# A change to a kernel

A Trainium2 kernel in raw Bass. Each change is traced through the code before it is run; then its result is given, and at the end why.

## The inputs

From the reference program:

~~~python
kernel_name = 'mk_gnn_resnorm_d1_gnn_r8_6d634c'
_drawn_inputs = setup_inputs
def setup_inputs(seed: int=0):
    np.random.seed(seed)
    _w = jnp.asarray
    def _rec_inputs():
        import jax
        import jax.numpy as jnp
        _gk = jax.random.key(seed)
        x = -0.000202 + 1 * jax.random.normal(jax.random.fold_in(_gk, 1), (12500, 64), jnp.float32)
        src = jax.random.randint(jax.random.fold_in(_gk, 2), (400000,), 0, 12500, jnp.int32)
        dst = jnp.minimum((12500 * jax.random.uniform(jax.random.fold_in(_gk, 3), (400000,)) ** 2.0).astype(jnp.int32), 99999)
        _o = jnp.argsort(dst, stable=True)
        src = src[_o]
        dst = dst[_o]
        edge_attr_64 = -8.47137e-05 + 0.99988 * jax.random.normal(jax.random.fold_in(_gk, 11), (400000, 64), jnp.float32)
        return (x, src, dst, edge_attr_64)
    x, src, dst, edge_attr_64 = _rec_inputs()
    def _L0_gnn_setup():
        import jax, jax.numpy as jnp
        import numpy as np
        D = 64
        N_ATOMS = 12500
        N_BONDS = 187500
        def _gated_mlp(x, W1, b1, W2, b2, G1, g1, G2, g2):
            h = jax.nn.silu(x @ W1 + b1)
            h = jax.nn.silu(h @ W2 + b2)
            g = jax.nn.silu(x @ G1 + g1)
            g = jax.nn.sigmoid(g @ G2 + g2)
            return h * g
        key = jax.random.key(seed)
        ks = jax.random.split(key, 8)
        s = 1.0 / np.sqrt(D)
        return {'atom_features': jax.random.normal(ks[0], (N_ATOMS, D), jnp.float32), 'bond_features': jax.random.normal(ks[1], (N_BONDS, D), jnp.float32), 'W1': jax.random.normal(ks[2], (D, D), jnp.float32) * s, 'b1': jnp.zeros((D,), jnp.float32), 'W2': jax.random.normal(ks[3], (D, D), jnp.float32) * s, 'b2': jnp.zeros((D,), jnp.float32), 'G1': jax.random.normal(ks[4], (D, D), jnp.float32) * s, 'g1': jnp.zeros((D,), jnp.float32), 'G2': jax.random.normal(ks[5], (D, D), jnp.float32) * s, 'g2': jnp.zeros((D,), jnp.float32), 'bond_atom_indices': jax.random.randint(ks[6], (N_BONDS, 2), 0, N_ATOMS, jnp.int32)}
    _L0_gnn_all = _L0_gnn_setup()
    _L0_gnn_in = {k: v for k, v in _L0_gnn_all.items() if k in ('W1', 'b1', 'W2', 'b2', 'G1', 'g1', 'G2', 'g2')}
    del _L0_gnn_all
    return {'x': x, 'src': src, 'dst': dst, 'edge_attr_64': edge_attr_64, 'L0_gnn_W1': _L0_gnn_in['W1'], 'L0_gnn_b1': _L0_gnn_in['b1'], 'L0_gnn_W2': _L0_gnn_in['W2'], 'L0_gnn_b2': _L0_gnn_in['b2'], 'L0_gnn_G1': _L0_gnn_in['G1'], 'L0_gnn_g1': _L0_gnn_in['g1'], 'L0_gnn_G2': _L0_gnn_in['G2'], 'L0_gnn_g2': _L0_gnn_in['g2']}
def setup_inputs(seed=0):
    import zlib
    import numpy as np
    out = dict(_drawn_inputs(seed))
    spreads = {'L0_gnn_b1': (0.0, 0.1),
     'L0_gnn_b2': (0.0, 0.1),
     'L0_gnn_g1': (0.0, 0.327),
     'L0_gnn_g2': (0.0, 0.1)}
    factors = {}
    for name, (base, spread) in spreads.items():
        noise = np.random.default_rng([zlib.crc32(name.encode()), seed]).standard_normal(out[name].shape)
        drawn = base * np.exp(spread * noise) if base else spread * noise
        out[name] = jnp.asarray(drawn.astype(out[name].dtype))
    for name, factor in factors.items():
        out[name] = (out[name] * factor).astype(out[name].dtype)
    return out
~~~

## The kernel

This version passes the check below.

~~~python
import numpy as np
import concourse.bass as bass
from concourse import mybir
from contextlib import ExitStack
P = 128
D = 64
NODES = 12500
EDGES = 400000
TILE = 128
TILES = 4
HALF = TILE * TILES
CHUNK = 2 * HALF
BODY = 4
CHUNKS = -(-EDGES // (CHUNK * BODY)) * BODY
HALVES = 2 * CHUNKS
WINDOW = 48
BLOCKS = -(-NODES // P)
NODES_PAD = BLOCKS * P
SUM_COLS = -(-NODES_PAD // WINDOW) * WINDOW
LEAD = 2
SLOTS = 4
ZEROS = SUM_COLS // 3, SUM_COLS * 2 // 3
WINDOWS = SUM_COLS // WINDOW
LAST_BASE = SUM_COLS - WINDOW
FINAL = 7
FINALS = BLOCKS // FINAL
DIRECT = 2
EPS = 1e-5
assert (FINAL + 1) * D <= HALF
assert FINALS * FINAL == BLOCKS and CHUNKS % BODY == 0 and CHUNKS <= HALF
assert BLOCKS == CHUNKS // BODY
def build(nc, x_nodes, x_edges, dst_firsts, dst_tiles, first_weights, second_weights, b_first, b_second, out):
    fp32, bf16, i32 = mybir.dt.float32, mybir.dt.bfloat16, mybir.dt.int32
    ALU, ACT, AX = mybir.AluOpType, mybir.ActivationFunctionType, mybir.AxisListType
    def exists(c):
        return not isinstance(c, int) or 0 <= c < CHUNKS
    def wait(eng, sem, value):
        if not isinstance(value, int) or value > 0:
            eng.wait_ge(sem, value)
    def pipeline(eng, step):
        for s in range(-LEAD, BODY):
            step(0, s)
        with eng.Fori(1, CHUNKS // BODY - 1) as j:
            for s in range(BODY):
                step(j, s)
        for s in range(BODY + LEAD):
            step(CHUNKS // BODY - 1, s)
    with ExitStack() as ctx:
        def sb(name, shape, dt=fp32):
            return ctx.enter_context(nc.sbuf_tensor(name, shape, dt))
        def ps(name, shape):
            return ctx.enter_context(nc.psum_tensor(name, shape, fp32))
        def sem(name):
            return ctx.enter_context(nc.semaphore(name))
        w1g1 = sb("w1g1", [P, P])
        w2g2 = sb("w2g2", [P, D])
        b1g1 = sb("b1g1", [P, 1])
        bias_in = sb("bias_in", [P, D])
        bias_two = sb("bias_two", [P, 2, D])
        bias_rest = sb("bias_rest", [P, 2, D])
        bias_mid = sb("bias_mid", [P, D], bf16)
        bias_rows = sb("bias_rows", [P, D], bf16)
        bias_ones = sb("bias_ones", [P, D], bf16)
        warm_rows = sb("warm_rows", [P, P], bf16)
        iota = sb("iota", [P, WINDOW])
        fold = sb("fold", [P, D])
        x_in = [sb(f"x_in{s}", [P, HALF]) for s in range(SLOTS)]
        hidden = [sb(f"hidden{s}", [P, 2, HALF]) for s in range(2)]
        silu = [sb(f"silu{s}", [P, 2 * TILES, D]) for s in range(2)]
        gate = [sb(f"gate{s}", [P, 2 * TILES, D]) for s in range(2)]
        msg = [sb(f"msg{s}", [P, 2 * TILES, D]) for s in range(2)]
        onehot = [sb(f"onehot{s}", [P, 2 * TILES, WINDOW]) for s in range(2)]
        dst_t = sb("dst_t", [P, CHUNKS, 2 * TILES], i32)
        dst_first = sb("dst_first", [P, CHUNKS], i32)
        base = sb("base", [P, CHUNKS])
        dst_starts = sb("dst_starts", [1, 2, CHUNKS], i32)
        starts = sb("starts", [1, 2, CHUNKS], i32)
        rel_ends = sb("rel_ends", [P, 2, CHUNKS])
        above = sb("above", [P, CHUNKS])
        outside = sb("outside", [P, HALF], bf16)
        chunk_outside = sb("chunk_outside", [1, CHUNKS], i32)
        most_outside = sb("most_outside", [1, 1], i32)
        rel = sb("rel", [P, CHUNKS, 2 * TILES])
        target = sb("target", [P, 1, 2 * TILES])
        staged = [sb(f"staged{s}", [P, 2, WINDOW]) for s in range(2)]
        sums = sb("sums", [P, SUM_COLS])
        x_t = sb("x_t", [D, P])
        fours = sb("fours", [D, 1])
        y = sb("y", [P, BLOCKS, D])
        sq = [sb(f"sq{s}", [P, FINAL, D]) for s in range(2)]
        stat = sb("stat", [P, 3, BLOCKS])
        eps = sb("eps", [P, 1])
        warm = sb("warm", [1, 1])
        p_first = [ps(f"p_first{s}", [P, 2, HALF]) for s in range(2)]
        p_second = [ps(f"p_second{s}", [P, 2, 2 * TILES, D]) for s in range(2)]
        w1_in, w2_in, b1_in = sem("w1_in"), sem("w2_in"), sem("b1_in")
        x_loaded = [sem(f"x_loaded{s}") for s in range(SLOTS)]
        dst_t_in = sem("dst_t_in")
        firsts_in, starts_in, base_ready, starts_ready = sem("firsts_in"), sem("starts_in"), sem("base_ready"), sem("starts_ready")
        fours_ready, x_t_in, x_scaled, x_added = sem("fours_ready"), sem("x_t_in"), sem("x_scaled"), sem("x_added")
        eps_ready = sem("eps_ready")
        iota_ready, consts = sem("iota_ready"), sem("consts")
        warm_rows_ready, bias_ones_ready, bias_step = sem("warm_rows_ready"), sem("bias_ones_ready"), sem("bias_step")
        first_begun, second_begun, seg_begun = sem("first_begun"), sem("second_begun"), sem("seg_begun")
        sums_zero, sums_third_zero = sem("sums_zero"), sem("sums_third_zero")
        rel_ready, rel_ended = sem("rel_ready"), sem("rel_ended")
        outside_step, outside_counted = sem("outside_step"), sem("outside_counted")
        chunk_outside_ready, most_ready = sem("chunk_outside_ready"), sem("most_ready")
        first_done, hidden_ready = sem("first_done"), sem("hidden_ready")
        second_done, silu_ready, gate_ready = sem("second_done"), sem("silu_ready"), sem("gate_ready")
        onehot_ready, msg_ready = sem("onehot_ready"), sem("msg_ready")
        biased, bias_two_in, bias_in_ready, second_warm = (sem("biased"), sem("bias_two_in"), sem("bias_in_ready"),
                                                           sem("second_warm"))
        w_biased = sem("sweep_biased")
        seg_done, sums_staged, sums_added = sem("seg_done"), sem("sums_staged"), sem("sums_added")
        w_x, w_first = sem("sweep_x"), sem("sweep_first")
        w_hidden, w_second, w_silu, w_gate = sem("sweep_hidden"), sem("sweep_second"), sem("sweep_silu"), sem("sweep_gate")
        w_msg, w_half = sem("sweep_msg"), sem("sweep_half")
        w_target, w_onehot, w_seg, w_added = sem("sweep_target"), sem("sweep_onehot"), sem("sweep_seg"), sem("sweep_added")
        swept = sem("swept")
        fold_done, y_copied = sem("fold_done"), sem("y_copied")
        squared, summed, std_ready, rstd_ready = sem("squared"), sem("summed"), sem("std_ready"), sem("rstd_ready")
        normed, direct_normed = sem("normed"), sem("direct_normed")
        stored = sem("stored")
        def folded(f):
            banks = [p[:, o, :, :].rearrange("p t d -> p (t d)") for p in p_second for o in range(2)]
            banks += [p[:, o, :] for p in p_first for o in range(2)]
            return banks[f % 8][:, 0:FINAL * D]
        def is_direct(f):
            return f % DIRECT == 1
        def directs(f):
            return sum(is_direct(g) for g in range(f + 1))
        def copies(f):
            return f + 1 - directs(f)
        def sweep(eng, chunk_work, sems, before=None, after=None, settle=None, finish=None):
            eng.wait_ge(most_ready, 1)
            most = eng.value_load(most_outside[0:1, 0:1])
            def work():
                if before:
                    before()
                eng.wait_ge(chunk_outside_ready, 1)
                with eng.Fori(0, CHUNKS) as c:
                    wide = eng.value_load(chunk_outside[0:1, bass.ds(c, 1)])
                    with eng.If(wide > 0):
                        chunk_work(c)
                    with eng.Else():
                        settle(c) if settle else eng.drain()
                        for sem, by in sems:
                            eng.sem_inc(sem, by)
                if after:
                    after()
            if finish:
                with eng.If(most < 1):
                    finish()
                with eng.Else():
                    work()
                    finish()
            else:
                with eng.If(most > 0):
                    work()
        def norm(eng, f, source, normed):
            cols = slice(f * FINAL, (f + 1) * FINAL)
            eng.tensor_tensor(y[:, cols, :], source,
                              stat[:, 2, cols].rearrange("p (b o) -> p b o", o=1).broadcast_to([P, FINAL, D]),
                              ALU.mult).then_inc(normed, 1)
        block = ctx.enter_context(nc.Block())
        @block.sync
        def _(sp):
            def load_x(j, s):
                sp.dma_start(x_in[s][:, :], x_edges[:, bass.ds(j * SLOTS + s, 1), :].rearrange("p a n -> p (a n)"))\
                  .then_inc(x_loaded[s], 16)
            def load_dst_t(j):
                part = bass.ds(j * BODY, BODY)
                sp.dma_start(dst_t[:, part, :], dst_tiles[:, part, :]).then_inc(dst_t_in, 16)
            def load_nodes(b):
                sp.dma_start(x_t[:, :], x_nodes[:, bass.ds(b, 1), :].rearrange("d a n -> d (a n)")).then_inc(x_t_in, 16)
            load_x(0, 0)
            load_x(0, 1)
            load_dst_t(0)
            for h in range(2):
                sp.dma_start(dst_first[D * h:D * h + D, :], dst_firsts[h:h + 1].rearrange("o c -> (o c)")
                             .partition_broadcast(D)).then_inc(firsts_in, 16)
            sp.dma_start(dst_starts[:, :, :].rearrange("p h c -> p (h c)"), dst_firsts.rearrange("(o h) c -> o (h c)", o=1))\
              .then_inc(starts_in, 16)
            load_x(0, 2)
            load_x(0, 3)
            load_dst_t(1)
            for j in range(1, 3):
                for s in range(SLOTS):
                    sp.wait_ge(first_done, (j - 1) * SLOTS + s + 1)
                    load_x(j, s)
                wait(sp, x_added, j - 1)
                load_nodes(j - 1)
                load_dst_t(j + 1)
            with sp.Fori(3, CHUNKS // SLOTS - 1) as j:
                for s in range(SLOTS):
                    sp.wait_ge(first_done, j * SLOTS + (s + 1 - SLOTS))
                    load_x(j, s)
                sp.wait_ge(x_added, j - 1)
                load_nodes(j - 1)
                load_dst_t(j + 1)
            for s in range(SLOTS):
                sp.wait_ge(first_done, CHUNKS - 2 * SLOTS + s + 1)
                load_x(CHUNKS // SLOTS - 1, s)
            for b in range(BLOCKS - 2, BLOCKS):
                sp.wait_ge(x_added, b)
                load_nodes(b)
            def chunk_work(c):
                sp.wait_ge(w_added, c * WINDOWS + 1)
                sp.dma_start(x_in[0][:, :], x_edges[:, bass.ds(c, 1), :].rearrange("p a n -> p (a n)"))\
                  .then_inc(w_x, 16)
            def before():
                sp.wait_ge(sums_added, HALVES)
                sp.sem_inc(w_x, 16)
            sweep(sp, chunk_work, [(w_x, 16)], before, settle=lambda c: sp.wait_ge(w_x, c * 16 + 16))
            for f in range(FINALS):
                if is_direct(f):
                    sp.wait_ge(direct_normed, directs(f))
                else:
                    sp.wait_ge(normed, copies(f))
                sp.dma_start(out[:, f * FINAL:(f + 1) * FINAL, :], y[:, f * FINAL:(f + 1) * FINAL, :])\
                  .then_inc(stored, 16)
            sp.wait_ge(stored, 16 * FINALS)
        @block.gpsimd
        def _(pool):
            pool.memset(warm_rows[:, :], 1.0).then_inc(warm_rows_ready, 1)
            pool.memset(bias_ones[:, :], 0.0).then_inc(bias_ones_ready, 1)
            pool.wait_ge(bias_ones_ready, 1)
            for k, rows in enumerate((slice(0, 1), slice(32, 34), slice(D, D + 1), slice(D + 32, D + 34))):
                pool.memset(bias_ones[rows, :], 1.0).then_inc(bias_ones_ready, 1)
                pool.wait_ge(bias_ones_ready, k + 2)
            pool.memset(fours[:, :], 4.0).then_inc(fours_ready, 1)
            pool.memset(eps[:, :], 4 * EPS).then_inc(eps_ready, 1)
            pool.iota(iota[:, :], [[1, WINDOW]], base=0, channel_multiplier=0,
                      allow_small_or_imprecise_dtypes=True).then_inc(iota_ready, 1)
            pool.memset(sums[:, ZEROS[0]:ZEROS[1]], 0.0).then_inc(sums_zero, 1)
            pool.wait_ge(bias_two_in, 16)
            pool.wait_ge(sums_zero, 1)
            for h in range(2):
                rows = slice(D * h, D * h + D)
                pool.tensor_copy(bias_in[rows, :], bias_two[rows, h, :]).then_inc(bias_in_ready, 1)
            pool.wait_ge(bias_in_ready, 2)
            pool.tensor_copy(bias_rows[:, :], bias_in[:, :]).then_inc(bias_step, 1)
            pool.wait_ge(bias_step, 1)
            pool.tensor_tensor(bias_rest[:, 0, :], bias_in[:, :], bias_rows[:, :], ALU.subtract).then_inc(bias_step, 1)
            pool.wait_ge(bias_step, 2)
            pool.tensor_copy(bias_mid[:, :], bias_rest[:, 0, :]).then_inc(bias_step, 1)
            pool.wait_ge(bias_step, 3)
            pool.tensor_tensor(bias_rest[:, 1, :], bias_rest[:, 0, :], bias_mid[:, :], ALU.subtract).then_inc(bias_step, 1)
            pool.wait_ge(bias_step, 4)
            for h in range(2):
                k = D * h + 32
                pool.tensor_copy(bias_rows[k:k + 32, :], bias_rest[k:k + 32, 1, :]).then_inc(bias_step, 1)
                pool.wait_ge(bias_step, 5 + 2 * h)
                pool.tensor_copy(bias_rows[k:k + 1, :], bias_mid[k:k + 1, :]).then_inc(bias_step, 1)
                pool.wait_ge(bias_step, 6 + 2 * h)
            pool.wait_ge(starts_in, 16)
            pool.tensor_scalar(starts[:, :, :], dst_starts[:, :, :], 0.0, float(LAST_BASE), ALU.max, ALU.min)\
                .then_inc(starts_ready, 1)
            pool.memset(sums[:, ZEROS[1]:], 0.0).then_inc(sums_zero, 1)
            def window_starts(c):
                return nc.values_load_multi_w_load_instructions(
                    starts[0:1, :, bass.ds(c, 1)].rearrange("p h o -> p (h o)"), engines=[mybir.EngineType.Pool],
                    min_val=0, max_val=LAST_BASE,
                    skip_runtime_bounds_check_because="bases() clamps every start on the chip")[1]
            def add_nodes(b):
                pool.wait_ge(x_t_in, b * 16 + 16)
                pool.tensor_tensor(x_t[:, :], x_t[:, :], fours[:, :].broadcast_to([D, P]), ALU.mult).then_inc(x_scaled, 1)
                cols = bass.ds(b * P, P)
                pool.wait_ge(x_scaled, b + 1)
                pool.wait_ge(sums_added, b * (2 * BODY) + 4)
                pool.tensor_tensor(sums[0:D, cols], sums[0:D, cols], x_t[:, :], ALU.add).then_inc(x_added, 1)
            def add(b, s):
                c = b * BODY + s
                at = window_starts(c)
                pool.wait_ge(sums_staged, c + 1)
                for h in range(2):
                    if s == 2 and h == 0:
                        pool.wait_ge(x_added, b + 1)
                    wait(pool, sums_added, c * 2 + h)
                    pool.tensor_tensor(sums[:, bass.ds(at[h], WINDOW)], sums[:, bass.ds(at[h], WINDOW)],
                                       staged[s % 2][:, h, :], ALU.add).then_inc(sums_added, 1)
                if s == 1:
                    add_nodes(b)
            pool.wait_ge(sums_zero, 2)
            pool.wait_ge(sums_third_zero, 1)
            pool.wait_ge(fours_ready, 1)
            pool.wait_ge(starts_ready, 1)
            for s in range(BODY):
                add(0, s)
            with pool.Fori(1, CHUNKS // BODY) as j:
                for s in range(BODY):
                    add(j, s)
            pool.memset(fold[:, :], -1 / D).then_inc(consts, 1)
            pool.wait_ge(consts, 1)
            for h in range(2):
                pool.affine_select(out=fold[:, :], in_=fold[:, :], compare_op=ALU.not_equal, fill=1 - 1 / D,
                                   base=-D * h, pattern=[[-1, D]], channel_multiplier=1).then_inc(consts, 1)
                pool.wait_ge(consts, 2 + h)
            for f in range(FINALS):
                if not is_direct(f):
                    pool.wait_ge(rstd_ready, f + 1)
                    pool.wait_ge(y_copied, copies(f))
                    norm(pool, f, y[:, f * FINAL:(f + 1) * FINAL, :], normed)
        @block.scalar
        def _(act):
            act.dma_start(w1g1[:, :], first_weights).then_inc(w1_in, 16)
            act.dma_start(b1g1[:, :], b_first).then_inc(b1_in, 16)
            act.dma_start(bias_two[:, :, :].rearrange("p k d -> p (k d)"), b_second.rearrange("k d -> (k d)")
                          .partition_broadcast(P)).then_inc(bias_two_in, 16)
            act.wait_ge(warm_rows_ready, 1)
            act.activation(warm[:, :], warm_rows[0:1, 0:1], ACT.Silu)
            act.dma_start(w2g2[:, :], second_weights).then_inc(w2_in, 16)
            def first(s, hidden_ready):
                act.activation(hidden[s % 2][:, :, :], p_first[s % 2][:, :, :], ACT.Silu, bias=b1g1[:, 0:1])\
                   .then_inc(hidden_ready, 1)
            def second(s, silu_ready, gate_ready):
                act.activation(silu[s % 2][:, :, :], p_second[s % 2][:, 0, :, :], ACT.Silu).then_inc(silu_ready, 1)
                act.activation(gate[s % 2][:, :, :], p_second[s % 2][:, 1, :, :], ACT.Tanh, scale=0.5).then_inc(gate_ready, 1)
            def step(j, s):
                c = j * BODY + s
                if exists(c):
                    act.wait_ge(second_done, c + 1)
                    wait(act, msg_ready, c - 1)
                    second(s, silu_ready, gate_ready)
                if exists(c + 2):
                    if isinstance(j, int) and c == -2:
                        act.wait_ge(b1_in, 16)
                    act.wait_ge(first_done, c + 3)
                    first(s + 2, hidden_ready)
            pipeline(act, step)
            def chunk_work(c):
                act.wait_ge(w_first, c + 1)
                first(0, w_hidden)
                act.wait_ge(w_second, c + 1)
                second(0, w_silu, w_gate)
            sweep(act, chunk_work, [(w_hidden, 1), (w_silu, 1), (w_gate, 1)])
            act.activation(warm[:, :], warm_rows[0:1, 0:1], ACT.Sqrt)
            act.wait_ge(eps_ready, 1)
            for f in range(FINALS + 1):
                if f < FINALS:
                    act.wait_ge(fold_done, f + 1)
                    if f >= 2:
                        act.wait_ge(summed, f - 1)
                    act.activation(sq[f % 2][:, :, :].rearrange("p b d -> p (b d)"), folded(f), ACT.Square, scale=0.125)\
                       .then_inc(squared, 1)
                    if not is_direct(f):
                        act.activation(y[:, f * FINAL:(f + 1) * FINAL, :].rearrange("p b d -> p (b d)"), folded(f), ACT.Copy)\
                           .then_inc(y_copied, 1)
                if f:
                    cols = slice((f - 1) * FINAL, f * FINAL)
                    act.wait_ge(summed, f)
                    act.activation(stat[:, 1, cols], stat[:, 0, cols], ACT.Sqrt, bias=eps[:, 0:1]).then_inc(std_ready, 1)
        @block.vector
        def _(dve):
            def hot(s, relative, onehot_ready):
                dve.tensor_tensor(onehot[s % 2][:, :, :],
                                  iota[:, :].rearrange("p (o w) -> p o w", o=1).broadcast_to([P, 2 * TILES, WINDOW]),
                                  relative.rearrange("p h (i o) -> p (h i) o", o=1)
                                  .broadcast_to([P, 2 * TILES, WINDOW]),
                                  ALU.is_equal).then_inc(onehot_ready, 1)
            def message(s, msg_ready):
                dve.scalar_tensor_tensor(msg[s % 2][:, :, :], gate[s % 2][:, :, :], 1.0, silu[s % 2][:, :, :],
                                         ALU.add, ALU.mult).then_inc(msg_ready, 1)
            def preset(biased):
                dve.tensor_copy(p_second[0][:, :, :, :], bias_two[:, :, :].rearrange("p k (o d) -> p k o d", o=1)
                                .broadcast_to([P, 2, 2 * TILES, D])).then_inc(biased, 1)
            def gated(c, s):
                dve.wait_ge(silu_ready, c + 1)
                dve.wait_ge(gate_ready, c + 1)
                message(s, msg_ready)
            def step(j, s):
                c = j * BODY + s
                if isinstance(j, int) and c == -2:
                    dve.memset(sums[:, 0:ZEROS[0]], 0.0).then_inc(sums_third_zero, 1)
                    dve.wait_ge(firsts_in, 32)
                    bases(slice(0, BODY))
                    dve.wait_ge(bias_two_in, 16)
                    dve.wait_ge(second_warm, 1)
                    preset(biased)
                    dve.wait_ge(dst_t_in, 16)
                    dve.wait_ge(base_ready, 1)
                    relative(0)
                    dve.wait_ge(iota_ready, 1)
                if exists(c) and s % 2 == 0:
                    gated(c, s)
                if exists(c - 1):
                    dve.wait_ge(seg_done, c)
                    wait(dve, sums_added, c * 2 - 4)
                    dve.tensor_copy(staged[(s - 1) % 2][:, :, :], p_first[(s - 1) % 2][:, :, 0:WINDOW])\
                       .then_inc(sums_staged, 1)
                if exists(c) and s % 2 == 1:
                    gated(c, s)
                if s % 2 == 0 and exists(c) and exists(c + 2):
                    preset(biased)
                if s == 3 and exists(c + 1):
                    dve.wait_ge(dst_t_in, j * 16 + 32)
                    if isinstance(j, int) and j == 0:
                        dve.wait_ge(base_ready, 2)
                    relative(j + 1)
                if exists(c + 1):
                    if s == 3 or isinstance(j, int) and c == -1:
                        dve.wait_ge(rel_ready, j + 1 + (s + 1) // BODY)
                    hot(s + 1, rel[:, bass.ds(c + 1, 1), :], onehot_ready)
                if exists(c) and s == 0:
                    rel_extremes(j)
                if isinstance(j, int) and c == 1:
                    bases(slice(BODY, CHUNKS))
                if isinstance(j, int) and c == CHUNKS - 3:
                    flag_outside()
                if isinstance(j, int) and c == CHUNKS - 1:
                    most()
            def relative(j):
                chunks = bass.ds(j * BODY, BODY)
                dve.tensor_tensor(rel[:, chunks, :], dst_t[:, chunks, :],
                                  base[:, chunks].rearrange("p (c o) -> p c o", o=1).broadcast_to([P, BODY, 2 * TILES]),
                                  ALU.subtract).then_inc(rel_ready, 1)
            def bases(part):
                dve.tensor_scalar(base[:, part], dst_first[:, part], 0.0, float(LAST_BASE), ALU.max, ALU.min)\
                   .then_inc(base_ready, 1)
            def rel_extremes(j):
                chunks = bass.ds(j * BODY, BODY)
                dve.tensor_reduce(rel_ends[:, 0, chunks], rel[:, chunks, :], AX.X, ALU.max).then_inc(rel_ended, 1)
                dve.tensor_reduce(rel_ends[:, 1, chunks], rel[:, chunks, :], AX.X, ALU.min).then_inc(rel_ended, 1)
            def flag_outside():
                dve.wait_ge(rel_ended, 2 * (CHUNKS // BODY))
                dve.tensor_scalar(above[:, :], rel_ends[:, 0, :], float(WINDOW - 1), None, ALU.is_gt)\
                   .then_inc(outside_step, 1)
                dve.wait_ge(outside_step, 1)
                dve.memset(outside[:, CHUNKS:], 0.0).then_inc(outside_step, 1)
                dve.scalar_tensor_tensor(outside[:, 0:CHUNKS], rel_ends[:, 1, :], 0.0, above[:, :], ALU.is_lt, ALU.add)\
                   .then_inc(outside_step, 1)
            def most():
                dve.wait_ge(outside_counted, 1)
                dve.tensor_copy(chunk_outside[:, :], p_second[0][0:1, 0, :, :].rearrange("p t d -> p (t d)")[:, 0:CHUNKS]).then_inc(chunk_outside_ready, 1)
                dve.tensor_reduce(most_outside[:, :], p_second[0][0:1, 0, :, :].rearrange("p t d -> p (t d)")[:, 0:CHUNKS], AX.X, ALU.max).then_inc(most_ready, 1)
            pipeline(dve, step)
            def chunk_work(c):
                chunk = bass.ds(c, 1)
                dve.wait_ge(w_target, c * (3 + WINDOWS) + 1)
                dve.tensor_scalar(target[:, :, :], rel[:, chunk, :], float(WINDOW), float(1 << 20),
                                  ALU.is_lt, ALU.mult).then_inc(w_target, 1)
                dve.wait_ge(w_target, c * (3 + WINDOWS) + 2)
                dve.scalar_tensor_tensor(target[:, :, :], rel[:, chunk, :], 0.0, target[:, :, :],
                                         ALU.is_ge, ALU.mult).then_inc(w_target, 1)
                dve.wait_ge(w_target, c * (3 + WINDOWS) + 3)
                dve.tensor_tensor(target[:, :, :], target[:, :, :], dst_t[:, chunk, :], ALU.add).then_inc(w_target, 1)
                dve.wait_ge(w_silu, c + 1)
                dve.wait_ge(w_gate, c + 1)
                preset(w_biased)
                message(0, w_msg)
                with dve.Fori(0, WINDOWS) as w:
                    n = c * WINDOWS + w
                    dve.wait_ge(w_target, c * (3 + WINDOWS) + w + 4)
                    hot(0, target[:, :, :], w_onehot)
                    dve.wait_ge(w_onehot, n + 1)
                    dve.tensor_scalar(target[:, :, :], target[:, :, :], float(WINDOW), None, ALU.subtract)\
                       .then_inc(w_target, 1)
                    dve.wait_ge(w_seg, n + 1)
                    window = bass.ds(w * WINDOW, WINDOW)
                    dve.tensor_tensor(sums[:, window], sums[:, window], p_first[1][:, 0, 0:WINDOW], ALU.add)\
                       .then_inc(w_half, 1)
                    dve.wait_ge(w_half, n + 1)
                    dve.tensor_tensor(sums[:, window], sums[:, window], p_first[1][:, 1, 0:WINDOW], ALU.add)\
                       .then_inc(w_added, 1)
            def before():
                dve.wait_ge(sums_added, HALVES)
                preset(w_biased)
                dve.sem_inc(w_added, 1)
                dve.sem_inc(w_target, 1)
            sweep(dve, chunk_work, [(w_target, 3 + WINDOWS), (w_biased, 1), (w_msg, 1), (w_onehot, WINDOWS),
                                    (w_half, WINDOWS), (w_added, WINDOWS)], before,
                  after=lambda: dve.drain().then_inc(swept, 1))
            def variance(f):
                cols = slice(f * FINAL, (f + 1) * FINAL)
                dve.wait_ge(squared, f + 1)
                dve.tensor_reduce(stat[:, 0, cols], sq[f % 2][:, :, :], AX.X, ALU.add).then_inc(summed, 1)
            def inverse(f):
                cols = slice(f * FINAL, (f + 1) * FINAL)
                dve.wait_ge(std_ready, f + 1)
                dve.reciprocal(stat[:, 2, cols], stat[:, 1, cols]).then_inc(rstd_ready, 1)
                if is_direct(f):
                    dve.wait_ge(rstd_ready, f + 1)
                    norm(dve, f, folded(f).rearrange("p (b d) -> p b d", d=D), direct_normed)
            for f in range(FINALS + 1):
                if f < FINALS:
                    variance(f)
                if f:
                    inverse(f - 1)
        @block.tensor
        def _(pe):
            def keep_warm(n):
                for _ in range(n):
                    pe.matmul(p_first[0][:, 0, :], warm_rows[:, :],
                              warm_rows[:, :].rearrange("p (o n) -> p o n", o=1).broadcast_to([P, TILES, P]),
                              start=True, stop=True, skip_group_check=True)
            pe.wait_ge(warm_rows_ready, 1)
            for o in range(2):
                warm = pe.matmul(p_second[0][:, o, :, :].rearrange("p t d -> p (t d)"), warm_rows[:, :],
                                 warm_rows[:, :].rearrange("p (o n) -> p o n", o=1).broadcast_to([P, TILES, P]),
                                 start=True, stop=True, skip_group_check=True)
            warm.then_inc(second_warm, 1)
            keep_warm(6)
            pe.wait_ge(w1_in, 16)
            def first(s, first_done):
                pe.sem_inc(first_begun, 1)
                for h in range(2):
                    rows = slice(D * h, D * h + D)
                    for o in range(2):
                        to = slice(D * o, D * o + D)
                        last = pe.matmul(p_first[s % 2][to, h, :], w1g1[rows, to], x_in[s % SLOTS][rows, :],
                                         start=True, stop=True)
                last.then_inc(first_done, 1)
            def second(s, second_done):
                pe.sem_inc(second_begun, 1)
                for o in range(2 if s % 2 else 0):
                    rows = slice(D * o, D * o + D)
                    for m in range(2):
                        pe.matmul(p_second[s % 2][D * m:D * m + D, o, :, :], bias_ones[rows, :],
                                  bias_rows[rows, :].rearrange("p (o n) -> p o n", o=1).broadcast_to([D, 2 * TILES, D]),
                                  start=True, stop=False, skip_group_check=True)
                for t in range(2 * TILES):
                    edges = slice(t * D, t * D + D)
                    for o in range(2):
                        rows = slice(D * o, D * o + D)
                        for h in range(2):
                            last = pe.matmul(p_second[s % 2][D * h:D * h + D, o, t, :], hidden[s % 2][rows, h, edges],
                                             w2g2[rows, :], start=False, stop=True, skip_group_check=True)
                last.then_inc(second_done, 1)
            def segment(s, p_seg, seg_done):
                pe.sem_inc(seg_begun, 1)
                for t in range(2 * TILES):
                    to = slice(D * (t % 2), D * (t % 2) + D)
                    for h in range(2):
                        edges = slice(D * h, D * h + D)
                        last = pe.matmul(p_seg[to, h, 0:WINDOW], msg[s % 2][edges, t, :], onehot[s % 2][edges, t, :],
                                         start=(t < 2), stop=(t >= 2 * TILES - 2), skip_group_check=True)
                last.then_inc(seg_done, 1)
            def begin():
                for c in range(4):
                    if c > 1:
                        if c == 2:
                            pe.wait_ge(bias_ones_ready, 5)
                            pe.wait_ge(bias_step, 8)
                            pe.wait_ge(w2_in, 16)
                            pe.wait_ge(biased, 1)
                        pe.wait_ge(hidden_ready, c - 1)
                        second(c - 2, second_done)
                    pe.wait_ge(x_loaded[c], 16)
                    first(c, first_done)
            def sums_of(c, s):
                pe.wait_ge(onehot_ready, c + 1)
                pe.wait_ge(msg_ready, c + 1)
                if not isinstance(c, int) or c + 2 < CHUNKS:
                    pe.wait_ge(hidden_ready, c + 3)
                if isinstance(c, int) and c >= CHUNKS - 2:
                    pe.wait_ge(sums_staged, c - 1)
                segment(s, p_first[s % 2], seg_done)
            begin()
            with pe.Fori(0, CHUNKS // BODY - 1) as j:
                for s in range(BODY):
                    c = j * BODY + s
                    sums_of(c, s)
                    if s % 2 == 0:
                        pe.wait_ge(biased, j * (BODY // 2) + (s // 2 + 2))
                    pe.wait_ge(gate_ready, c + 1)
                    second(s + 2, second_done)
                    pe.wait_ge(sums_staged, c + 1)
                    pe.wait_ge(x_loaded[s], j * 16 + 32)
                    first(s + 4, first_done)
            for s in range(BODY):
                c = CHUNKS - BODY + s
                if s == 3:
                    pe.wait_ge(gate_ready, CHUNKS - 1)
                    pe.wait_ge(outside_step, 3)
                    pe.matmul(p_second[0][:, 0, :, :].rearrange("p t d -> p (t d)"), warm_rows[:, :],
                              outside[:, :], start=True, stop=True, skip_group_check=True).then_inc(outside_counted, 1)
                sums_of(c, s)
                if s < 2:
                    if s == 0:
                        pe.wait_ge(biased, CHUNKS // 2)
                    pe.wait_ge(gate_ready, c + 1)
                    second(s + 2, second_done)
            def chunk_work(c):
                pe.wait_ge(w_x, c * 16 + 32)
                first(0, w_first)
                pe.wait_ge(w_hidden, c + 1)
                pe.wait_ge(w_biased, c + 1)
                second(0, w_second)
                with pe.Fori(0, WINDOWS) as w:
                    n = c * WINDOWS + w
                    pe.wait_ge(w_msg, c + 1)
                    pe.wait_ge(w_onehot, n + 1)
                    pe.wait_ge(w_added, n + 1)
                    segment(0, p_first[1], w_seg)
            def finish():
                pe.wait_ge(chunk_outside_ready, 1)
                keep_warm(4)
                pe.wait_ge(consts, 3)
                pe.wait_ge(sums_added, HALVES)
                pe.wait_ge(x_added, BLOCKS)
                for f in range(FINALS):
                    if f >= 8:
                        pe.wait_ge(squared, f - 7)
                        if is_direct(f - 8):
                            pe.wait_ge(direct_normed, directs(f - 8))
                        else:
                            pe.wait_ge(y_copied, copies(f - 8))
                    for b in range(FINAL):
                        n = f * FINAL + b
                        for o in range(2):
                            nodes = slice(n * P + o * D, n * P + (o + 1) * D)
                            last = pe.matmul(folded(f)[o * D:(o + 1) * D, b * D:(b + 1) * D], sums[:, nodes], fold[:, :],
                                             start=True, stop=True, skip_group_check=True)
                    last.then_inc(fold_done, 1)
            sweep(pe, chunk_work, [(w_first, 1), (w_second, 1), (w_seg, WINDOWS)],
                  before=lambda: pe.wait_ge(sums_added, HALVES),
                  after=lambda: pe.wait_ge(swept, 1), finish=finish)
def kernel(x, src, dst, edge_attr_64, L0_gnn_W1, L0_gnn_b1, L0_gnn_W2, L0_gnn_b2,
           L0_gnn_G1, L0_gnn_g1, L0_gnn_G2, L0_gnn_g2):
    import concourse.bacc as bacc
    from concourse.bass_utils import run_bass_kernel_spmd
    f32 = np.float32
    e = np.zeros((CHUNKS * CHUNK, D), f32)
    e[:EDGES] = np.asarray(edge_attr_64)
    d = np.full((CHUNKS * CHUNK,), NODES, np.int32)
    d[:EDGES] = np.asarray(dst)
    n = np.zeros((NODES_PAD, D), f32)
    n[:NODES] = np.asarray(x)
    w1g1 = np.concatenate([np.asarray(L0_gnn_W1), np.asarray(L0_gnn_G1)], 1)
    w2g2 = np.concatenate([np.asarray(L0_gnn_W2), np.asarray(L0_gnn_G2)], 0)
    arrays = {
        "x_nodes": n.T.reshape(D, BLOCKS, P),
        "x_edges": e.reshape(CHUNKS, 2, HALF, D).transpose(1, 3, 0, 2).reshape(P, CHUNKS, HALF),
        "dst_firsts": d.reshape(CHUNKS, 2, HALF)[:, :, 0].T,
        "dst_tiles": d.reshape(CHUNKS, 2, 2 * TILES, D).transpose(1, 3, 0, 2).reshape(P, CHUNKS, 2 * TILES),
        "w_first": np.concatenate([w1g1, w1g1], 0),
        "w_second": w2g2,
        "b_first": np.concatenate([np.asarray(L0_gnn_b1), np.asarray(L0_gnn_g1)]).reshape(P, 1),
        "b_second": np.stack([np.asarray(L0_gnn_b2), np.asarray(L0_gnn_g2)], 0),
    }
    arrays = {k: np.ascontiguousarray(v) for k, v in arrays.items()}
    nc = bacc.Bacc("TRN2", target_bir_lowering=False, num_devices=1)
    args = [nc.dram_tensor(k, v.shape, mybir.dt.from_np(v.dtype), kind="ExternalInput").ap()
            for k, v in arrays.items()]
    out = nc.dram_tensor("out", (P, BLOCKS, D), mybir.dt.float32, kind="ExternalOutput").ap()
    build(nc, *args, out)
    r = run_bass_kernel_spmd(nc, [arrays], core_ids=[0])
    return np.ascontiguousarray(r.results[0]["out"].transpose(1, 0, 2).reshape(NODES_PAD, D)[:NODES])
~~~

## The check

Each version is built for the chip and then run in the instruction-level simulator with its race detector on. The run must end, and the outputs must be finite and agree with the reference within bounds. A version can fail by a data race, a semaphore race, a deadlock, NaN or inf, wrong values, a read of memory that it has not written, or a refusal by the build. The simulator fills memory that was never written with NaN and refuses most reads of bytes that still belong to an earlier tile. The race detector takes semaphore waits and drains, with what follows from them, as order. Queue order serves between TensorE's matmuls and transposes, except in the row-tile case below; on another engine it does not order a compute instruction's write after an earlier compute instruction's read, whatever the distance. It also counts as data races, when nothing orders them, two engines on one PSUM bank and 32-partition quadrant, reads included; two matmuls from different row tiles of one tiling mode into one bank and quadrant; and two Pool instructions in which different Q7 cores both read or both write the same 16 partitions, the cores being counted from each operand's start partition. A wait on an engine's compute instruction covers its earlier compute instructions. Most reads of SBUF or PSUM bytes last written under another tensor's name are refused, padding included.

## Change 1, to the kernel above

~~~diff
--- before.py
+++ after.py
@@ -11,6 +11,7 @@
 HALF = TILE * TILES
 CHUNK = 2 * HALF
 BODY = 4
+PRESETS = 3
 CHUNKS = -(-EDGES // (CHUNK * BODY)) * BODY
 HALVES = 2 * CHUNKS
 WINDOW = 48
@@ -72,7 +73,7 @@
         onehot = [sb(f"onehot{s}", [P, 2 * TILES, WINDOW]) for s in range(2)]
         dst_t = sb("dst_t", [P, CHUNKS, 2 * TILES], i32)
         dst_first = sb("dst_first", [P, CHUNKS], i32)
-        base = sb("base", [P, CHUNKS])
+        base = sb("base", [P, CHUNKS], i32)
         dst_starts = sb("dst_starts", [1, 2, CHUNKS], i32)
         starts = sb("starts", [1, 2, CHUNKS], i32)
         rel_ends = sb("rel_ends", [P, 2, CHUNKS])
@@ -80,7 +81,7 @@
         outside = sb("outside", [P, HALF], bf16)
         chunk_outside = sb("chunk_outside", [1, CHUNKS], i32)
         most_outside = sb("most_outside", [1, 1], i32)
-        rel = sb("rel", [P, CHUNKS, 2 * TILES])
+        rel = sb("rel", [P, CHUNKS, 2 * TILES], i32)
         target = sb("target", [P, 1, 2 * TILES])
         staged = [sb(f"staged{s}", [P, 2, WINDOW]) for s in range(2)]
         sums = sb("sums", [P, SUM_COLS])
@@ -103,7 +104,7 @@
         warm_rows_ready, bias_ones_ready, bias_step = sem("warm_rows_ready"), sem("bias_ones_ready"), sem("bias_step")
         first_begun, second_begun, seg_begun = sem("first_begun"), sem("second_begun"), sem("seg_begun")
         sums_zero, sums_third_zero = sem("sums_zero"), sem("sums_third_zero")
-        rel_ready, rel_ended = sem("rel_ready"), sem("rel_ended")
+        first_rel_ready, rel_ready, rel_ended = sem("first_rel_ready"), sem("rel_ready"), sem("rel_ended")
         outside_step, outside_counted = sem("outside_step"), sem("outside_counted")
         chunk_outside_ready, most_ready = sem("chunk_outside_ready"), sem("most_ready")
         first_done, hidden_ready = sem("first_done"), sem("hidden_ready")
@@ -270,6 +271,12 @@
                 pool.wait_ge(x_scaled, b + 1)
                 pool.wait_ge(sums_added, b * (2 * BODY) + 4)
                 pool.tensor_tensor(sums[0:D, cols], sums[0:D, cols], x_t[:, :], ALU.add).then_inc(x_added, 1)
+            def relative(j):
+                chunks = bass.ds(j * BODY, BODY)
+                pool.wait_ge(dst_t_in, j * 16 + 16)
+                pool.tensor_tensor(rel[:, chunks, :], dst_t[:, chunks, :],
+                                   base[:, chunks].rearrange("p (c o) -> p c o", o=1).broadcast_to([P, BODY, 2 * TILES]),
+                                   ALU.subtract).then_inc(rel_ready, 1)
             def add(b, s):
                 c = b * BODY + s
                 at = window_starts(c)
@@ -280,6 +287,10 @@
                     wait(pool, sums_added, c * 2 + h)
                     pool.tensor_tensor(sums[:, bass.ds(at[h], WINDOW)], sums[:, bass.ds(at[h], WINDOW)],
                                        staged[s % 2][:, h, :], ALU.add).then_inc(sums_added, 1)
+                if s == 0 and not (isinstance(b, int) and b == BLOCKS - 1):
+                    if isinstance(b, int) and b == 0:
+                        pool.wait_ge(base_ready, 2)
+                    relative(b + 1)
                 if s == 1:
                     add_nodes(b)
             pool.wait_ge(sums_zero, 2)
@@ -288,9 +299,11 @@
             pool.wait_ge(starts_ready, 1)
             for s in range(BODY):
                 add(0, s)
-            with pool.Fori(1, CHUNKS // BODY) as j:
+            with pool.Fori(1, CHUNKS // BODY - 1) as j:
                 for s in range(BODY):
                     add(j, s)
+            for s in range(BODY):
+                add(BLOCKS - 1, s)
             pool.memset(fold[:, :], -1 / D).then_inc(consts, 1)
             pool.wait_ge(consts, 1)
             for h in range(2):
@@ -362,8 +375,8 @@
             def message(s, msg_ready):
                 dve.scalar_tensor_tensor(msg[s % 2][:, :, :], gate[s % 2][:, :, :], 1.0, silu[s % 2][:, :, :],
                                          ALU.add, ALU.mult).then_inc(msg_ready, 1)
-            def preset(biased):
-                dve.tensor_copy(p_second[0][:, :, :, :], bias_two[:, :, :].rearrange("p k (o d) -> p k o d", o=1)
+            def preset(s, biased):
+                dve.tensor_copy(p_second[s % 2][:, :, :, :], bias_two[:, :, :].rearrange("p k (o d) -> p k o d", o=1)
                                 .broadcast_to([P, 2, 2 * TILES, D])).then_inc(biased, 1)
             def gated(c, s):
                 dve.wait_ge(silu_ready, c + 1)
@@ -377,10 +390,11 @@
                     bases(slice(0, BODY))
                     dve.wait_ge(bias_two_in, 16)
                     dve.wait_ge(second_warm, 1)
-                    preset(biased)
+                    preset(0, biased)
+                    preset(1, biased)
                     dve.wait_ge(dst_t_in, 16)
                     dve.wait_ge(base_ready, 1)
-                    relative(0)
+                    relative_first()
                     dve.wait_ge(iota_ready, 1)
                 if exists(c) and s % 2 == 0:
                     gated(c, s)
@@ -391,16 +405,13 @@
                        .then_inc(sums_staged, 1)
                 if exists(c) and s % 2 == 1:
                     gated(c, s)
-                if s % 2 == 0 and exists(c) and exists(c + 2):
-                    preset(biased)
-                if s == 3 and exists(c + 1):
-                    dve.wait_ge(dst_t_in, j * 16 + 32)
-                    if isinstance(j, int) and j == 0:
-                        dve.wait_ge(base_ready, 2)
-                    relative(j + 1)
+                if (s + 2) % BODY < PRESETS and exists(c) and exists(c + 2):
+                    preset(s, biased)
                 if exists(c + 1):
-                    if s == 3 or isinstance(j, int) and c == -1:
-                        dve.wait_ge(rel_ready, j + 1 + (s + 1) // BODY)
+                    if isinstance(j, int) and c == -1:
+                        dve.wait_ge(first_rel_ready, 1)
+                    if s == 3:
+                        dve.wait_ge(rel_ready, j + 1)
                     hot(s + 1, rel[:, bass.ds(c + 1, 1), :], onehot_ready)
                 if exists(c) and s == 0:
                     rel_extremes(j)
@@ -410,11 +421,10 @@
                     flag_outside()
                 if isinstance(j, int) and c == CHUNKS - 1:
                     most()
-            def relative(j):
-                chunks = bass.ds(j * BODY, BODY)
-                dve.tensor_tensor(rel[:, chunks, :], dst_t[:, chunks, :],
-                                  base[:, chunks].rearrange("p (c o) -> p c o", o=1).broadcast_to([P, BODY, 2 * TILES]),
-                                  ALU.subtract).then_inc(rel_ready, 1)
+            def relative_first():
+                dve.tensor_tensor(rel[:, 0:BODY, :], dst_t[:, 0:BODY, :],
+                                  base[:, 0:BODY].rearrange("p (c o) -> p c o", o=1).broadcast_to([P, BODY, 2 * TILES]),
+                                  ALU.subtract).then_inc(first_rel_ready, 1)
             def bases(part):
                 dve.tensor_scalar(base[:, part], dst_first[:, part], 0.0, float(LAST_BASE), ALU.max, ALU.min)\
                    .then_inc(base_ready, 1)
@@ -447,7 +457,7 @@
                 dve.tensor_tensor(target[:, :, :], target[:, :, :], dst_t[:, chunk, :], ALU.add).then_inc(w_target, 1)
                 dve.wait_ge(w_silu, c + 1)
                 dve.wait_ge(w_gate, c + 1)
-                preset(w_biased)
+                preset(0, w_biased)
                 message(0, w_msg)
                 with dve.Fori(0, WINDOWS) as w:
                     n = c * WINDOWS + w
@@ -465,7 +475,7 @@
                        .then_inc(w_added, 1)
             def before():
                 dve.wait_ge(sums_added, HALVES)
-                preset(w_biased)
+                preset(0, w_biased)
                 dve.sem_inc(w_added, 1)
                 dve.sem_inc(w_target, 1)
             sweep(dve, chunk_work, [(w_target, 3 + WINDOWS), (w_biased, 1), (w_msg, 1), (w_onehot, WINDOWS),
@@ -495,12 +505,12 @@
                               warm_rows[:, :].rearrange("p (o n) -> p o n", o=1).broadcast_to([P, TILES, P]),
                               start=True, stop=True, skip_group_check=True)
             pe.wait_ge(warm_rows_ready, 1)
-            for o in range(2):
-                warm = pe.matmul(p_second[0][:, o, :, :].rearrange("p t d -> p (t d)"), warm_rows[:, :],
+            for n in range(4):
+                warm = pe.matmul(p_second[n // 2][:, n % 2, :, :].rearrange("p t d -> p (t d)"), warm_rows[:, :],
                                  warm_rows[:, :].rearrange("p (o n) -> p o n", o=1).broadcast_to([P, TILES, P]),
                                  start=True, stop=True, skip_group_check=True)
             warm.then_inc(second_warm, 1)
-            keep_warm(6)
+            keep_warm(4)
             pe.wait_ge(w1_in, 16)
             def first(s, first_done):
                 pe.sem_inc(first_begun, 1)
@@ -513,7 +523,7 @@
                 last.then_inc(first_done, 1)
             def second(s, second_done):
                 pe.sem_inc(second_begun, 1)
-                for o in range(2 if s % 2 else 0):
+                for o in range(2 if s % BODY >= PRESETS else 0):
                     rows = slice(D * o, D * o + D)
                     for m in range(2):
                         pe.matmul(p_second[s % 2][D * m:D * m + D, o, :, :], bias_ones[rows, :],
@@ -536,6 +546,8 @@
                         last = pe.matmul(p_seg[to, h, 0:WINDOW], msg[s % 2][edges, t, :], onehot[s % 2][edges, t, :],
                                          start=(t < 2), stop=(t >= 2 * TILES - 2), skip_group_check=True)
                 last.then_inc(seg_done, 1)
+            def presets(j, s):
+                return j * PRESETS + (s // BODY * PRESETS + s % BODY + 1)
             def begin():
                 for c in range(4):
                     if c > 1:
@@ -543,8 +555,8 @@
                             pe.wait_ge(bias_ones_ready, 5)
                             pe.wait_ge(bias_step, 8)
                             pe.wait_ge(w2_in, 16)
-                            pe.wait_ge(biased, 1)
                         pe.wait_ge(hidden_ready, c - 1)
+                        pe.wait_ge(biased, c - 1)
                         second(c - 2, second_done)
                     pe.wait_ge(x_loaded[c], 16)
                     first(c, first_done)
@@ -561,8 +573,8 @@
                 for s in range(BODY):
                     c = j * BODY + s
                     sums_of(c, s)
-                    if s % 2 == 0:
-                        pe.wait_ge(biased, j * (BODY // 2) + (s // 2 + 2))
+                    if (s + 2) % BODY < PRESETS:
+                        pe.wait_ge(biased, presets(j, s + 2))
                     pe.wait_ge(gate_ready, c + 1)
                     second(s + 2, second_done)
                     pe.wait_ge(sums_staged, c + 1)
@@ -577,8 +589,8 @@
                               outside[:, :], start=True, stop=True, skip_group_check=True).then_inc(outside_counted, 1)
                 sums_of(c, s)
                 if s < 2:
-                    if s == 0:
-                        pe.wait_ge(biased, CHUNKS // 2)
+                    if (s + 2) % BODY < PRESETS:
+                        pe.wait_ge(biased, presets(CHUNKS // BODY - 1, s + 2))
                     pe.wait_ge(gate_ready, c + 1)
                     second(s + 2, second_done)
             def chunk_work(c):
~~~

### Trace

1. The hunks, in order.
- `PRESETS = 3` is new.
- `base` and `rel` become int32, same bytes.
- Semaphore `first_rel_ready` is new.
- Pool gains `relative(j)`, called in `add` at s=0. Its loop stops at block 96, and block 97 is unrolled.
- `preset(s, biased)` now picks `p_second[s % 2]`, and the first step presets both.
- In the DVE step, presets follow `(s + 2) % BODY < PRESETS`. The old `dst_t_in` and `base_ready` waits and `relative(j + 1)` go.
- `relative_first` replaces `relative(0)`.
- The sweep uses `preset(0, w_biased)`.
- PE warms all four `p_second` banks, and `keep_warm` runs 4 instead of 6.
- `second` does bias matmuls only for s%4==3.
- `presets(j, s)` supplies the `biased` thresholds.

2. Constants: 400000/4096 rounds up to 98 blocks, so CHUNKS=392 and BLOCKS=98. Chunks with c%4<3 number 294.
Which presets are issued? Step -2 issues chunks 0 and 1. Step s of block j issues chunk c+2 for s=0, 2, 3, so block 0 gives chunks 2, 4, 5. In block 97 only s=0 passes `exists(c + 2)`, giving chunk 390. The order is 0,1,2,4,5,6,8..., and the total is 2+3*97+1=294.

3. Thresholds on PE. `begin` waits 1 before second(0) and 2 before second(1). In the loop `presets(j, s+2)` gives 3j+3 at s=0, 3j+4 at s=2 and 3j+5 at s=3. For j=0 these are 3, 4, 5, matching chunks 2, 4, 5. For j=50 they are 153, 154, 155. Chunk 202 is preset number 50*3+3=153, so that agrees. In the tail, presets(97, 2)=294. At tail s=1, (1+2)%4=3 needs no wait and uses the bias matmuls. Each count names exactly its own preset.

4. Can a preset overwrite or collide with a live `p_second` buffer? At s=3 the DVE runs `gated(c, s)`, whose `dve.wait_ge(gate_ready, c + 1)` follows ACT's last read of `p_second[1]` for chunk c. ACT in turn waited `second_done, c + 1`, so PE's writes are finished. The next PE write to that buffer is second(c+2), behind the `biased` wait. At s=0 and s=2 the even `gated` call also precedes the preset. For chunk 3, PE writes its bias itself after `pe.wait_ge(gate_ready, c + 1)` with c=1, and no DVE preset targets that buffer until step 3. No two engines share a bank at once. The first presets wait `second_warm`, incremented by the last of the four warm matmuls, and PE's matmuls complete in program order.

5. Does `start=False` add onto the DVE's values in `p_second[1]`? The Trainium skill (PSUM) says vector writes leave the has_written bits alone, so TensorE must have set them. Each warm matmul covers 128 partitions by 512 columns of one bank, and n=0..3 reaches both banks of both buffers. Second(3) uses start=True for two 64-partition outputs per bank. Each clears only its own quadrants and then sets all 512 columns. Chunk 5 therefore finds every bit set and accumulates on the preset bias. The even buffer meets only start=False until the `outside` matmul, which itself writes all 512 columns of bank 0, so the sweep's preset also works. Values hold.

6. The bias setup waits, `bias_ones_ready` 5 and `bias_step` 8, remain in `begin` at c==2, before second(3). Reads of `bias_rows` stay ordered.

7. Pool `relative(j)`: operands are `rel`, `dst_t` and `base`, all int32 in SBUF, full 128 partitions from 0, with a step-0 broadcast on the last dim. Pool touches no PSUM here. Values are at most 12544 in magnitude, exact by the fp32 path or an integer one. `bases` writes int32 from int32 clamped to whole numbers. Is the mixed dtype legal downstream? `hot` compares fp32 iota with int32 `rel`; the passing kernel gave the DVE an int32 and an fp32 input in its old `relative`, and the Trainium skill says VectorE converts integers to fp32. `rel_extremes` reduces int32 to fp32 by max/min, not a sum. `target` operations read int32 `rel` in the same manner. No rule printed is broken.

8. Order of data for the Pool subtraction. `base[:, 4:]` is written by DVE at c==1 with `base_ready` reaching 2, and Pool waits for 2 in block 0 before `relative(1)`. `dst_t` block b+1: the wait is (b+1)*16+16, equal to the old DVE value b*16+32. Block 0 waits 32 for loads 0 and 1, and block 96 waits 1568=98*16 for load 97, issued by sync at j=96.
Could a later load fill the count? Load b+2 is issued after `x_added` b and `first_done` 4b+4, so it may be in flight, exactly as beside the old DVE wait. Load b+3 needs `x_added` b+1, which follows Pool's own wait, since `relative` precedes `add_nodes(b)`. The old code had the same bound through `sums_staged`. The overlap has not grown, but DMA completion is not FIFO on a queue according to the Trainium skill, so this stays a small residual.

9. Readers of `rel`. Chunk 0's `hot` waits `first_rel_ready` 1, which also precedes `rel_extremes(0)`. At step (j,3) the DVE waits `rel_ready, j + 1`; Pool's relative(1) gives 1 and relative(97) gives 97, waited at j=96. That wait covers block j+1 for `hot` and the next `rel_extremes`. Each region of `rel` is written once, so there is no overwrite hazard. The sweep's DVE read of `dst_t` lost its direct wait, but Pool waited for the load before raising `rel_ready`, so the order follows transitively. Block 0 has the direct 16.

10. Is there a cycle between DVE and Pool? DVE (0,3) waits `rel_ready` 1. Pool needs `sums_staged` 1, given at DVE (0,1), and `base_ready` 2, given at that step's end. DVE (0,3) also needs `sums_added` 2, which add(0,0) delivers before `relative(1)`. In block j, Pool needs `sums_staged` 4j+1 from DVE (j,1), before (j,3). Previous `add_nodes(j-1)` needs load_nodes(j-1), behind `first_done` 4j; first(4j-1) is issued in PE block j-2. Load j+1 follows it in sync's loop with no new dependency. `presets` follow `gated` and need nothing from PE's waiting second(c+2). No cycle appears.

11. The Pool loop split: add(0), Fori 1..96, then add(97,s) with `b == BLOCKS - 1` suppressing `relative(98)`. Sums, `x_added` and window starts keep the old counts. The inserted Pool instruction writes only `rel`, and its operands start at partition 0, so every core keeps its own partitions. Neighbouring adds retain their `sums_added` waits. The tiles keep their sizes, so there is no space question.

12. Weighing: the riskiest new access is the DVE preset of `p_second[1]` at s=3, closed by `dve.wait_ge(gate_ready, c + 1)` before it and `pe.wait_ge(biased, presets(j, s + 2))` after it, with bits set by the four warm matmuls. The Pool `rel` write is closed by `rel_ready, j + 1`. What remains is an unseen builder objection to the int32 Pool subtraction or to mixed compares, and the shared `dst_t_in` count. The forecast is a pass.

Verdict before the run: it passes the check (chance of passing: 88 in 100).

### Result

The version failed with a semaphore race.

~~~text
SemaphoreRace: Pool (I-294) waits for semaphore $107 dst_t_in >= 32, which can be met by SP (I-60) (incremented it to 32) and also by SP (I-70) (incremented it to 48): on hardware the wait may pass after either.
~~~

## Trying a fix

Step 8 found it and kept it as a residual: I-60 is load 1, I-70 load 2, and nothing holds load 2 behind Pool's wait for 32. A repair must order each later load after the wait before it; `load_dst_t` covers DVE's 16 too.

~~~diff
--- before.py
+++ after.py
@@ -172,4 +172,7 @@
                   .then_inc(x_loaded[s], 16)
             def load_dst_t(j):
+                if isinstance(j, int) and j == 1:
+                    sp.wait_ge(first_rel_ready, 1)
+                wait(sp, rel_ready, j - 1)
                 part = bass.ds(j * BODY, BODY)
                 sp.dma_start(dst_t[:, part, :], dst_tiles[:, part, :]).then_inc(dst_t_in, 16)
~~~

Load 1 now follows `relative_first`, and load j+1 follows `relative(j)`, which has passed its wait, so no uncounted increment can meet it. The risk is a cycle through SP: `relative(j)` needs `sums_staged` 4j-3, which rests on edge loads up to block j-1 and `dst_t` load j, all issued earlier. A second fault hidden behind this one remains possible. Chance of passing: 88 in 100.

The patched version passed the check.

The run confirms that ordering each load behind the previous count's wait closes the race and brings no deadlock in the simulator; the patched version was not run on a chip. The patch cures the fault. The sentence that a repair must order each later load after the wait is too strict: ordering it after the loads that the wait counts would serve too. Load 1 no longer overlaps load 0's wait, and SP's later transfers queue behind the new waits. The check never reported DVE's wait for 16, so the `first_rel_ready` line is not proven needed by a run.

## Why change 1 failed

An increment that a wait for at least a count did not count is safe when it is ordered after the wait, or after the increments that the wait counted. Load 2 had neither order.

The passing kernel also issued load 2 without either order, but its DVE waited at (0,3), after `seg_done` 3. PE had by then waited `x_loaded[0]` 32, for a load issued on SP after `load_dst_t(1)`. That this established the count for the checker is likely, not shown.

A chip could be harmed: the Trainium skill (DMA: Bandwidth & Descriptors) says that the engines of a DMA finish independently, so load 2's early increments can fill the count while part of load 1 is missing, and `rel` is then computed from bad `dst_t`. This was not run.

The trace in hindsight. Step 8 met the place and closed it wrongly. It wrote that load b+2 "may be in flight, exactly as beside the old DVE wait", then "The overlap has not grown", and left "a small residual". Its bound on load b+3 holds, but load b+2 alone makes the race. That the old and new waits had equal protection was assumed.

The printed code showed the difference. The old DVE wait followed PE's `x_loaded` waits of 32 through `seg_done`. The new Pool wait follows `sums_staged` 1 and `base_ready` 2, which need segment(0) but not those later PE waits.

For b=0 the step's "`x_added` b" is `x_added` 0, no wait at all. In later blocks `x_added` b comes before `relative(b + 1)`, so it does not order load b+2 behind it either. The patched version supplies that order with `rel_ready`.

Step 12's "shared `dst_t_in` count" named the risk but gave it too little weight.

To carry over. When a wait on a shared DMA count moves to another engine, list what that engine has already waited for, and check that the load raising the count past the awaited value is ordered after that wait or after the loads that it counts. A later load possibly in flight with neither order, where the engine's earlier waits do not already establish the count, is a finding, not a residual.
